# A change to a kernel

A Trainium2 kernel in raw Bass. Each change is traced through the code before it is run; then its result is given, and at the end why.

## The inputs

From the reference program:

~~~python
kernel_name = 'mk_flamingo_gated_d2_seqx_r4_f86d08'
~~~

The reference program's inputs, by name, type and shape:

~~~text
x: float32 [16, 100, 256]
ctx_768: float32 [16, 361, 192]
g_xattn: float32 [2]
g_ffn: float32 [2]
L0_xattn_Wq: float32 [256, 256]
L0_xattn_bq: float32 [256]
L0_xattn_Wk: float32 [192, 256]
L0_xattn_bk: float32 [256]
L0_xattn_Wv: float32 [192, 256]
L0_xattn_bv: float32 [256]
L0_xattn_W1: float32 [256, 512]
L0_xattn_b1: float32 [512]
L0_xattn_W2: float32 [512, 256]
L0_xattn_b2: float32 [256]
L0_ffn_Wq: float32 [256, 512]
L0_ffn_bq: float32 [512]
L0_ffn_bn_gamma: float32 [64]
L0_ffn_bn_beta: float32 [64]
L0_ffn_sub_key0: float32 [32, 32]
L0_ffn_sub_key1: float32 [32, 32]
L0_ffn_expert_down: float32 [256, 256]
L0_ffn_expert_up: float32 [256, 256]
L1_xattn_Wq: float32 [256, 512]
L1_xattn_Wk: float32 [192, 512]
L1_xattn_Wv: float32 [192, 512]
L1_xattn_Wo: float32 [512, 256]
L1_xattn_bo: float32 [256]
L1_ffn_w1: float32 [8, 256, 1024]
L1_ffn_w2: float32 [8, 1024, 256]
~~~

## The kernel

This version passes the check below. Parts that the changes do not touch are left out, as marked.

~~~python
from contextlib import ExitStack
import concourse.bass as bass
from concourse import mybir
F32 = mybir.dt.float32
BF16 = mybir.dt.bfloat16
F32R = mybir.dt.float32r
ALU = mybir.AluOpType
ACT = mybir.ActivationFunctionType
AX = mybir.AxisListType
B, S, D = 16, 100, 256
M, DC = 361, 192
DT = DC - 128
MP = M + 1
KEY0, VAL0, KEY1, VAL1 = (slice(0, 256), slice(256, 512), slice(512, 1024), slice(1024, 1536))
H0, D0 = 16, 16
H1, D1 = 8, 64
HID = 512
MSTART = [0, 128, M - 128]
OVERLAP = 2 * 128 - MSTART[2]
TOP, NKEY, NEXP = 4, 32, 256
WK = B * 4
EPS = 1e-5
TINY = 1e-24
def program(nc, x, ctxT, g_xattn, g_ffn, Wq0, bq0, Wk0, bk0, Wv0, bv0, W1, b1, W2, b2, Wqf, bqf, gamma, beta,
            key0, key1, downT, up, Wq1, Wk1, Wv1, Wo1, bo1, w1T, w2, out):
    with ExitStack() as stack:
        def sb(name, shape, dt=F32):
            return stack.enter_context(nc.sbuf_tensor(name, shape, dt))
        def sem(name):
            return stack.enter_context(nc.semaphore(name))
# ... lines 31 to 40 left out
        wctx = sb("wctx", [128, 4, 1536], F32R)
        bq0s = sb("bq0s", [128, 2]); bk0s = sb("bk0s", [128, 2]); bqfs = sb("bqfs", [128, 4])
        bv0b = sb("bv0b", [128, D]); bv0m = sb("bv0m", [128, D])
        b1b = sb("b1b", [S, HID]); b2b = sb("b2b", [S, D]); bo1b = sb("bo1b", [S, D])
        gb2 = sb("gb2", [S, D]); gbo = sb("gbo", [S, D])
        gate = sb("gate", [128, 4]); tgate = sb("tgate", [128, 4])
        gam = sb("gam", [128, 1]); bet = sb("bet", [128, 1])
        keys = sb("keys", [128, NKEY])
# ... lines 49 to 52 left out
        negupper = sb("negupper", [128, 1])
        headmask1 = sb("headmask1", [128, 2])
        ones4 = sb("ones4", [128, 4])
        lastmask = sb("lastmask", [128, 1])
# ... lines 57 to 59 left out
        xs = sb("xs", [S, B, D])
        hidden = sb("hidden", [S, B, NEXP])
        qall = sb("qall", [128, 4, B * S])
        qstat = sb("qstat", [128, 4, B, 6])
# ... lines 64 to 66 left out
        stat = sb("stat", [S, 2, 6]); mv = sb("mv", [S, 2, 2]); rstd = sb("rstd", [S, 2, 1]); vare = sb("vare", [S, 2, 1])
        xl = sb("xl", [S, 2, D]); xT = sb("xT", [128, 2, S]); xT2 = sb("xT2", [128, 2, S])
        mx = sb("mx", [S, H0]); parts = sb("parts", [S, 2, 96], BF16); mxb = sb("mxb", [96, 2, 8, S], BF16)
        oTp = sb("oTp", [128, 4, S]); rden = sb("rden", [S, H0]); o = sb("o", [S, HID]); oT = sb("oT", [128, 4, S])
        early = stack.enter_context(ExitStack())
        def sb1(name, shape, dt=F32):
            return early.enter_context(nc.sbuf_tensor(name, shape, dt))
        wq0 = sb1("wq0", [128, 2, D])
        w1s = sb1("w1s", [128, 2, HID]); w2s = sb1("w2s", [128, 4, D]); wqf = sb1("wqf", [128, 2, HID])
        downs = sb1("downs", [128, 2, NEXP])
        e1 = sb1("e1", [128, 4, D]); e2 = sb1("e2", [128, 4, D])
        qT = sb1("qT", [128, 2, S]); qm = sb1("qm", [128, 2, 2, S])
        qhi = sb1("qhi", [128, 2, 2, S], F32R); qlo = sb1("qlo", [128, 2, 2, S], F32R)
        khi = sb1("khi", [128, 2, MP], F32R); klo = sb1("klo", [128, 2, MP], F32R)
        qstack = sb1("qstack", [96, 2, 2, 4, 2, S], F32R); kstack = sb1("kstack", [96, 2, 2, 4, MP], F32R)
# ... lines 82 to 89 stand in the diff
        st_full = [sem(f"st_full{i}") for i in range(2)]
        st_free = [sem(f"st_free{i}") for i in range(2)]
        o_full = sem("o_full"); o_free = sem("o_free")
        tail_full = sem("tail_full"); tail_free = sem("tail_free")
        ln1_stat = sem("ln1_stat"); ln1_var = sem("ln1_var"); ln1_eps = sem("ln1_eps"); ln1_rstd = sem("ln1_rstd"); xl1_ready = sem("xl1_ready")
# ... lines 95 to 101 stand in the diff
        def need(eng, s, value):
            if not isinstance(value, int) or value > 0:
                eng.wait_ge(s, value)
        NEXT = ["k0", "k1", "xT", "q"]
        RING = ["v0", "v1", "v2", "prod", "s0", "s1", "s2", "k0", "s3", "s4", "s5", "xT", "s6", "s7", "k1", "q", "s8", "s9", "s10",
                "s11", "s12", "s13", "s14", "s15"]
        ST = ["m0"] + [f"t{i}" for i in range(6)] + ["m1"] + [f"t{i}" for i in range(6, 12)]
        TAIL = ["nat", "oT", "h", "hT", "y", "x2T", "down", "qf"]
        def ring(name, b):
            if isinstance(b, int) and b < 0:
                return NEXT.index(name), 0
            order = RING if not isinstance(b, int) or b < B - 1 else [n for n in RING if n not in NEXT]
            i = order.index(name)
            return i % 4, b * (len(RING) // 4) + i // 4 + 1
        def stb(name, b):
# ... lines 117 to 120 left out
        def steps(eng, step):
            step(0, 0, True, False, True)
            with eng.Fori(0, (B - 2) // 2) as i:
                step(i * 2 + 1, 1, True, True, True)
                step(i * 2 + 2, 0, True, True, True)
            step(B - 1, 1, True, True, False)
            step(B, 0, False, True, False)
        chunk = [slice(m, m + 128) for m in MSTART]
        PASSES = [(0, 0), (0, 1), (1, 0), (2, 2), (3, 3)]
        def split_hi(act, n, loaded_sem, hi):
            act.wait_ge(loaded_sem, 48 * n + 48)
            nc.scalar.activation(cparts[:, 0, :], ctx[:, 0, :], ACT.Identity).then_inc(hi, 1)
            nc.scalar.activation(cparts[:, 3, :], ctx[:, 1, :], ACT.Identity).then_inc(hi, 1)
        def split_lo(pool, n, hi, lo):
            pool.wait_ge(hi, 2 * n + 2)
            nc.gpsimd.tensor_tensor(cparts[:, 1, :], ctx[:, 0, :], cparts[:, 0, :].bitcast(F32), ALU.subtract).then_inc(lo, 1)
        def split_mix(dve, n, hi, mix):
            dve.wait_ge(hi, 2 * n + 2)
            nc.vector.scalar_tensor_tensor(cparts[:, 2, :], cparts[:, 3, :].bitcast(F32), negupper[:], ctx[:, 1, :], ALU.mult,
                                           ALU.add).then_inc(mix, 1)
        def load_context(eng, b, done):
            eng.dma_start(ctx[:, 0, 0:M], ctxT[b, 0:128, :]).then_inc(done, 16)
            for i in range(2):
                eng.dma_start(ctx[64 * i:64 * i + 64, 1, 0:M], ctxT[b, 128:DC, :]).then_inc(done, 16)
        wstage = qall[:].rearrange("p c n -> p (c n)")[:, 0:2 * 1536].rearrange("p (k n) -> p k n", k=2)
# ... lines 146 to 180 stand in the diff
                    for a, part in enumerate((khi, khi, klo)):
                        for q in range(4):
                            sp.dma_start(kstack[32 * a:32 * a + 32, p, :, q, :].bitcast(F32),
                                         part[32 * q:32 * q + 32, :, :].bitcast(F32)).then_inc(kstack_loaded, 16)
                    sp.wait_ge(q_lo, b + 1)
                    for a, part in enumerate((qhi, qlo, qhi)):
                        for q in range(4):
                            sp.dma_start(qstack[32 * a:32 * a + 32, p, :, q, :, :].bitcast(F32),
                                         part[32 * q:32 * q + 32, :, :, :].bitcast(F32)).then_inc(qstack_loaded, 16)
                def next_context(b):
                    sp.wait_ge(ctx_lo, b)
                    sp.wait_ge(ctx_mix, b)
                    load_context(sp, b, ctx_loaded)
                def step(b, p, two_more):
                    bk, n = ring("prod", b)
                    sp.wait_ge(ring_full[bk], n + 1)
                    load_experts(b + 1)
                    if two_more:
                        next_context(b + 2)
# ... lines 200 to 211 stand in the diff
                    nc.gpsimd.memset(t[:], 0.0).then_inc(zeroed, 1)
                for t in (quads, ones4, lastmask, v0):
                    nc.gpsimd.memset(t[:], 1.0).then_inc(zeroed, 1)
                nc.gpsimd.memset(headmask1[:], D1 ** -0.5).then_inc(zeroed, 1)
                nc.gpsimd.memset(ctx[:, :, M:MP], 0.0).then_inc(padded, 1)
                nc.gpsimd.memset(negupper[:], -1.0).then_inc(zeroed, 1)
                nc.gpsimd.memset(negones[:], -1.0).then_inc(consts_ready, 1)
                nc.gpsimd.memset(half[:], -0.5).then_inc(consts_ready, 1)
                nc.gpsimd.memset(eps[:], EPS).then_inc(consts_ready, 1)
                pool.wait_ge(zeroed, 11)
                done = [0]
                def select(ap, pattern, base, op, fill, cm=1):
                    done[0] += 1
                    nc.gpsimd.affine_select(out=ap, in_=ap, compare_op=op, fill=fill, base=base, pattern=pattern,
                                            channel_multiplier=cm).then_inc(selected, 1)
                    pool.wait_ge(selected, done[0])
                for t in (ident, identb):
                    select(t[:], [[-1, 128]], 0, ALU.not_equal, 1.0)
                for off in (0, 64, -64):
                    select(samedim[:], [[-1, 128]], off, ALU.not_equal, 1.0 / 8)
                for off in (0, -32):
                    select(partmask[:], [[-1, 8]], off, ALU.not_equal, 1.0)
                for t, n in ((headmask1, 2), (ones4, 4)):
                    select(t[:], [[-128 // n, n]], 0, ALU.is_ge, 0.0)
                    select(t[:], [[128 // n, n]], 128 // n - 1, ALU.is_ge, 0.0, cm=-1)
                select(quads[:], [[-32, 4], [-16, 2]], 0, ALU.is_ge, 0.0)
                select(quads[:], [[32, 4], [16, 2]], 15, ALU.is_ge, 0.0, cm=-1)
                for i in range(2):
                    nc.gpsimd.tensor_tensor(quads[:, i, :], quads[:, i, :], quads[:, i + 2, :], ALU.add).then_inc(halves, 1)
                pool.wait_ge(halves, 2)
                nc.gpsimd.tensor_tensor(pairmask[:], quads[:, 0, :], quads[:, 1, :], ALU.add).then_inc(halves, 1)
                pool.wait_ge(halves, 3)
# ... lines 244 to 255 stand in the diff
                    pool.wait_ge(ln1_eps, b + 1)
                    nc.gpsimd.tensor_tensor(rstd[:, 0, :], vare[:, 0, :], half[0:S, :], ALU.pow).then_inc(ln1_rstd, 1)
                def bias_residual(b):
                    pool.wait_ge(xl1_ready, b + 1)
                    nc.gpsimd.tensor_tensor(xs[:, b, :], xs[:, b, :], gb2[:], ALU.add).then_inc(biased, 1)
                def mask_queries(b):
                    bk, n = ring("q", b - 1)
                    pool.wait_ge(ring_free[bk], n + 1)
                    nc.gpsimd.tensor_tensor(
                        qm[:], qT[:].unsqueeze(2).broadcast_to([128, 2, 2, S]),
                        pairmask[:].unsqueeze(1).unsqueeze(3).broadcast_to([128, 2, 2, S]), ALU.mult).then_inc(q_masked, 1)
                    pool.wait_ge(q_hi, b + 1)
                    nc.gpsimd.tensor_tensor(qlo[:], qm[:], qhi[:].bitcast(F32), ALU.subtract).then_inc(q_lo, 1)
                def step(b, p, attn, after, more):
                    if more:
                        root1(b + 1)
                        split_lo(pool, b + 1, ctx_hi, ctx_lo)
                    if after:
                        t = b - 1
                        pool.wait_ge(ln2_var, t + 1)
                        nc.gpsimd.tensor_tensor(vare[:, 1, :], mv[:, 1, 1:2], eps[:], ALU.add).then_inc(ln2_eps, 1)
                        pool.wait_ge(ln2_eps, t + 1)
                        nc.gpsimd.tensor_tensor(rstd[:, 1, :], vare[:, 1, :], half[0:S, :], ALU.pow).then_inc(ln2_rstd, 1)
                    if more:
                        bias_residual(b + 1)
# ... lines 281 to 296 stand in the diff
                    nc.scalar.activation(dst, src, func).then_inc(tail_free, 1)
                def round_keys(b, c):
                    bk, n = ring(f"k{c}", b - 1)
                    act.wait_ge(ring_full[bk], n + 1)
                    nc.scalar.activation(khi[:, c, :], bank(bk, MP), ACT.Identity, bias=bk0s[:, c:c + 1]).then_inc(k_hi, 1)
                def drain_xT(b):
                    bk, n = ring("xT", b - 1)
                    act.wait_ge(ring_full[bk], n + 1)
                    nc.scalar.activation(xT[:], bank(bk, 2, S), ACT.Copy).then_inc(ring_free[bk], 1)
                def round_queries(b):
                    act.wait_ge(q_masked, b + 1)
                    nc.scalar.activation(qhi[:], qm[:], ACT.Identity).then_inc(q_hi, 1)
                def step(b, p, attn, after, more):
                    t = b - 1
                    if after:
                        drain_tail("oT", t, oT[:, 0:2, :], bank(7, 2, S))
                    if more:
                        bk, n = ring("v2", b)
                        act.wait_ge(ring_full[bk], n + 1)
                        split_hi(act, b + 1, ctx_loaded, ctx_hi)
# ... lines 317 to 321 left out
                        round_keys(b + 1, 1)
                    if after:
                        drain_tail("x2T", t, xT2[:], bank(7, 2, S))
                        drain_tail("down", t, hidden[:, t, :], bank(7, NEXP, parts=S))
                    def exponentials(*chunks):
                        for i in chunks:
                            sb_, n = stb(f"t{i}", b)
                            act.wait_ge(st_full[sb_], n + 1)
                            nc.scalar.activation(prob[:, i // 3 % 2, i % 3, :, :], bank(4 + sb_, 4, S), ACT.Exp,
                                                 scale=D0 ** -0.5).then_inc(st_free[sb_], 1)
                    if attn:
                        exponentials(0, 1)
                    if more:
                        round_queries(b + 1)
                    if attn:
# ... lines 337 to 360 stand in the diff
                    nc.vector.bn_stats(stat[:, k, :], xs[:, b, :]).then_inc(stat_sem, 1)
                    dve.wait_ge(stat_sem, b + 1)
                    carry()
                    nc.vector.bn_aggr(mv[:, k, :], stat[:, k, :]).then_inc(var_sem, 1)
                def norm_apply(b, k, rstd_sem, ready):
                    dve.wait_ge(rstd_sem, b + 1)
                    nc.vector.tensor_scalar(xl[:, k, :], xs[:, b, :], mv[:, k, 0:1], rstd[:, k, :], ALU.subtract,
                                            ALU.mult).then_inc(ready, 1)
                def key_remainder(b, c):
                    bk, n = ring(f"k{c}", b - 1)
                    dve.wait_ge(k_hi, 2 * b + c + 1)
                    nc.vector.scalar_tensor_tensor(klo[:, c, :], bank(bk, MP), bk0s[:, c:c + 1], khi[:, c, :].bitcast(F32),
                                                   ALU.add, ALU.subtract).then_inc(ring_free[bk], 1)
                def bias_queries(b):
                    bk, n = ring("q", b - 1)
                    dve.wait_ge(ring_full[bk], n + 1)
                    nc.vector.tensor_tensor(qT[:], bank(bk, 2, S), bq0s[:].unsqueeze(2).broadcast_to([128, 2, S]),
                                            ALU.add).then_inc(ring_free[bk], 1)
                def step(b, p, attn, after, more):
                    t = b - 1
                    def drain_values(mc):
# ... lines 382 to 384 left out
                        if mc < 2:
                            nc.vector.tensor_tensor(v0[:, mc, :, 0:D0], src, bv0b[:].rearrange("p (h d) -> p h d", h=H0),
                                                    ALU.add).then_inc(ring_free[bk], 1)
                        else:
                            nc.vector.scalar_tensor_tensor(v0[:, mc, :, 0:D0], src, lastmask[:],
                                                           bv0m[:].rearrange("p (h d) -> p h d", h=H0), ALU.mult,
# ... lines 391 to 395 left out
                    def split(c):
# ... lines 397 to 401 left out
                        nc.vector.tensor_tensor(parts[:, c, 32:40], mx[:, 8 * c:8 * c + 8], parts[:, c, 0:8],
                                                ALU.subtract).then_inc(parts_ready, 1)
                    def spread(c):
                        k, n = stb(f"m{c}", b)
                        dve.wait_ge(st_full[k], n + 1)
                        nc.vector.tensor_tensor(mxb[:, c, :, :],
                                                bank(4 + k, S, parts=96, dt=BF16).unsqueeze(1).broadcast_to([96, 8, S]),
                                                partmask[:].unsqueeze(2).broadcast_to([96, 8, S]), ALU.mult).then_inc(st_free[k], 1)
                    if attn:
                        drain_values(0)
                    if after:
# ... lines 413 to 416 left out
                        nc.vector.tensor_tensor(o[:, 0:D].rearrange("p (h d) -> p h d", h=H0), nat[:, :, 0:D0],
                                                rden[:].unsqueeze(2).broadcast_to([S, H0, D0]), ALU.mult).then_inc(tail_free, 1)
# ... lines 419 to 421 left out
                    if more:
                        norm(b + 1, 0, ln1_stat, ln1_var, ln1_rstd, xl1_ready)
# ... lines 424 to 426 left out
                    if after:
                        dve.wait_ge(tail_full, tail("h", t) + 1)
                        nc.vector.tensor_tensor(h[:], bank(7, HID, parts=S), b1b[:], ALU.add).then_inc(tail_free, 1)
                    if more:
                        split_mix(dve, b + 1, ctx_hi, ctx_mix)
                        norm_apply(b + 1, 0, ln1_rstd, xl1_ready)
                    if attn:
                        maxima(2)
                    if attn:
                        bk, n = ring("prod", b)
                        dve.wait_ge(ring_full[bk], n + 1)
                        if isinstance(b, int) and b == 0:
# ... lines 439 to 448 left out
                    if after:
                        dve.wait_ge(tail_full, tail("y", t) + 1)
                        dve.wait_ge(biased, t + 1)
                        nc.vector.scalar_tensor_tensor(xs[:, t, :], bank(7, D, parts=S), tgate[0:S, 0:1], xs[:, t, :],
                                                       ALU.mult, ALU.add).then_inc(tail_free, 1)
                        dve.wait_ge(tail_free, tail("y", t) + 1)
                        norm(t, 1, ln2_stat, ln2_var, ln2_rstd, xl2_ready)
# ... lines 456 to 467 left out
                    if attn:
                        maxima(8)
                        maxima(9)
                    if attn:
                        for i in range(10, 16):
                            maxima(i)
                        split(1)
                        spread(1)
                    if after:
                        dve.wait_ge(tail_full, tail("qf", t) + 1)
                        nc.vector.tensor_tensor(qall[:, :, bass.ts(t, S)], bank(7, 4, S), bqfs[:].unsqueeze(2).broadcast_to([128, 4, S]),
                                                ALU.add).then_inc(tail_free, 1)
                    if after:
                        dve.wait_ge(tail_free, tail("qf", t) + 1)
# ... lines 482 to 498 stand in the diff
                    bk, n = ring(name, b)
                    need(pe, ring_free[bk], n)
                    for j in range(len(pairs)):
                        lhs, rhs = pairs[j]
                        last = nc.tensor.matmul(dst(bk), lhs, rhs, start=j == 0, stop=j == len(pairs) - 1)
                    last.then_inc(ring_full[bk], 1)
                def keys(b, c):
                    pe.wait_ge(ctx_lo, b + 1)
                    pe.wait_ge(ctx_mix, b + 1)
                    cols = slice(KEY0.start + 128 * c, KEY0.start + 128 * c + 128)
                    project(f"k{c}", b - 1, lambda k: bank(k, MP), [(wctx[:, w, cols], cparts[:, x, :]) for w, x in PASSES])
                def transpose_x(b):
                    bk, n = ring("xT", b - 1)
                    need(pe, ring_free[bk], n)
                    pe.wait_ge(xl1_ready, b + 1)
# ... lines 514 to 516 left out
                def queries(b):
# ... lines 518 to 521 left out
                    for mo in range(2):
                        for k in range(2):
                            last = nc.tensor.matmul(bank(bk, 2, S)[:, mo, :], wq0[:, k, 128 * mo:128 * mo + 128], xT[:, k, :],
                                                    start=k == 0, stop=k == 1)
                    last.then_inc(ring_full[bk], 1)
                def step(b, p, attn, after, more):
# ... lines 528 to 542 left out
                    def tscores(i):
                        g, mc = divmod(i, 3)
                        c = g // 2
                        hs = slice(4 * (g % 2), 4 * (g % 2) + 4)
# ... lines 547 to 569 left out
                    def values_of(mc):
                        project(f"v{mc}", b, lambda k: bank(k, D), [(cparts[:, x, chunk[mc]], wctx[:, w, VAL0]) for w, x in PASSES])
                    def expert_product(mo):
                        bk, n = ring("prod", b)
                        if mo == 0:
                            pe.wait_ge(e_loaded, 32 * b + 32)
# ... lines 576 to 581 left out
                    def product_queries(half_):
                        for mo in (2 * half_, 2 * half_ + 1):
                            for k in range(2):
                                last = nc.tensor.matmul(bank(7, 4, S)[:, mo, :], wqf[:, k, 128 * mo:128 * mo + 128], xT2[:, k, :],
# ... lines 586 to 608 left out
                    if after:
                        open_tail("h")
                        for k in range(2):
                            last = nc.tensor.matmul(bank(7, HID, parts=S), oT[:, k, :], w1s[:, k, :], start=k == 0, stop=k == 1)
# ... lines 613 to 624 left out
                    if more:
                        keys(b + 1, 0)
                    if attn:
                        scores(5)
                    if after:
                        open_tail("y")
                        for k in range(4):
                            last = nc.tensor.matmul(bank(7, D, parts=S), hT[:, k, :], w2s[:, k, :], start=k == 0, stop=k == 3)
# ... lines 633 to 635 left out
                    if more:
                        transpose_x(b + 1)
                        keys(b + 1, 1)
# ... lines 639 to 650 left out
                    if after:
                        open_tail("down")
                        for k in range(2):
                            last = nc.tensor.matmul(bank(7, NEXP, parts=S), xT2[:, k, :], downs[:, k, :], start=k == 0, stop=k == 1)
# ... lines 655 to 664 left out
                            tscores(i)
                            values(i - 2)
                        values(4)
                    if after:
                        open_tail("qf")
                        product_queries(0)
                    if attn:
                        put_parts(1)
                    if after:
                        product_queries(1).then_inc(tail_full, 1)
                    if attn:
                        values(5)
                        for i in range(6, 12):
                            tscores(i)
                            if i >= 8:
# ... lines 680 to 688 stand in the diff
        agg = sb("agg", [128, 4, 2]); mean = sb("mean", [128, 1]); dev = sb("dev", [128, 4]); spreads = sb("spreads", [128, 4])
        varq = sb("varq", [128, 1]); rstdq = sb("rstdq", [128, 1]); qscale = sb("qscale", [128, 1]); qshift = sb("qshift", [128, 1])
        keysq = sb("keysq", [128, NKEY]); keyn = sb("keyn", [128, 1]); keyr = sb("keyr", [128, 1])
        keyd = sb("keyd", [128, 128]); keyT = sb("keyT", [128, 128])
        ups = sb("ups", [128, 2, D]); wq1 = sb("wq1", [128, 2, HID]); wo1 = sb("wo1", [128, 4, D])
        weights_loaded = sem("weights_loaded"); agg_ready = sem("agg_ready"); mean_summed = sem("mean_summed"); bn_step = sem("bn_step")
        spread_summed = sem("spread_summed"); varq_ready = sem("varq_ready"); rstdq_ready = sem("rstdq_ready")
        rstdq_eps = sem("rstdq_eps"); keyn_ready = sem("keyn_ready"); keyr_ready = sem("keyr_ready"); keyd_ready = sem("keyd_ready")
        keyT_full = sem("keyT_full"); gelu_done = sem("gelu_done")
        with nc.Block() as block:
            @block.sync
            def _(sp):
                for w, src in ((ups, up), (wq1, Wq1), (wo1, Wo1)):
                    sp.dma_start(w[:], src.rearrange("(k p) n -> p k n", p=128)).then_inc(weights_loaded, 16)
                sp.wait_ge(weights_loaded, 3 * 16)
# ... lines 704 to 724 left out
            def _(dve):
# ... lines 726 to 735 left out
                then(nc.vector.tensor_scalar(dev[:], agg[:, :, 0], mean[:], None, ALU.subtract))
                then(nc.vector.tensor_tensor(dev[:], dev[:], dev[:], ALU.mult))
                then(nc.vector.tensor_tensor(spreads[:], dev[:], agg[:, :, 1], ALU.add))
                then(nc.vector.tensor_tensor(keysq[:], keys[:], keys[:], ALU.mult))
# ... lines 740 to 745 left out
                for i in range(4):
                    q = slice(32 * i, 32 * i + 32)
                    nc.vector.tensor_scalar(keyd[q, q], keys[q, :], keyr[q, :], None, ALU.mult).then_inc(keyd_ready, 1)
                dve.wait_ge(rstdq_ready, 1)
                then(nc.vector.tensor_tensor(qscale[:], rstdq[:], gam[:], ALU.mult))
                then(nc.vector.tensor_tensor(mean[:], mean[:], qscale[:], ALU.mult))
                then(nc.vector.tensor_tensor(qshift[:], bet[:], mean[:], ALU.subtract))
# ... lines 753 to 763 left out
        ctx3_loaded = sem("ctx3_loaded"); ctx3_hi = sem("ctx3_hi"); ctx3_lo = sem("ctx3_lo"); ctx3_mix = sem("ctx3_mix")
        filled = sem("filled"); stored = sem("stored"); negmax_ready = sem("negmax_ready")
        a_full = [sem(f"a_full{i}") for i in range(4)]
        a_free = [sem(f"a_free{i}") for i in range(4)]
        t_full = sem("t_full"); t_free = sem("t_free"); pv_full = sem("pv_full"); pv_free = sem("pv_free")
        f_full = sem("f_full"); f_free = sem("f_free"); r_full = sem("r_full"); r_free = sem("r_free")
        ln3_stat = sem("ln3_stat"); ln3_var = sem("ln3_var"); ln3_eps = sem("ln3_eps"); ln3_rstd = sem("ln3_rstd"); xl3_ready = sem("xl3_ready")
        ln4_stat = sem("ln4_stat"); ln4_var = sem("ln4_var"); ln4_eps = sem("ln4_eps"); ln4_rstd = sem("ln4_rstd"); xl4_ready = sem("xl4_ready")
        biased3 = sem("biased3"); rden1_ready = sem("rden1_ready")
        qn_ready = sem("qn_ready"); qsq_ready = sem("qsq_ready"); rn_ready = sem("rn_ready"); expo_ready = sem("expo_ready")
        top_ready = sem("top_ready"); floor_set = sem("floor_set"); marked_ready = sem("marked_ready"); kept_ready = sem("kept_ready")
        den_ready = sem("den_ready"); rdn_ready = sem("rdn_ready"); prb_ready = sem("prb_ready"); outer_ready = sem("outer_ready")
        halved = sem("halved"); wt_ready = sem("wt_ready"); beyond_ready = sem("beyond_ready"); wt_whole = sem("wt_whole"); gw_ready = sem("gw_ready")
# ... lines 777 to 781 left out
        def f3(name, b):
            if not isinstance(b, int):
                return 7 + 5 * b + F3.index(name)
            uses = [(s, n) for s in range(-2, B) for n in F3 if (s < B - 2 if n in ("n2", "sc") else -1 <= s < B - 1)]
# ... lines 786 to 788 left out
        def steps(eng, step):
# ... lines 790 to 792 left out
            with eng.Fori(1, B - 2) as b:
                step(b, True, True, True, True)
            step(B - 2, True, True, True, False)
            step(B - 1, True, True, False, False)
            step(B, False, True, False, False)
        with nc.Block() as block:
            @block.sync
            def _(sp):
                def store(t):
                    sp.wait_ge(r_free, r3("out", t) + 1)
                    sp.dma_start(out[t], xs[:, t, :]).then_inc(stored, 16)
# ... lines 804 to 809 left out
                with sp.Fori(1, B - 1) as b:
                    next_context(b + 1)
                    store(b - 1)
                store(B - 2)
                store(B - 1)
                sp.wait_ge(stored, 16 * B)
            @block.gpsimd
            def _(pool):
# ... lines 818 to 823 left out
                def step(b, attn, after, mix, choose):
                    t, m, f = b - 1, b + 1, b + 2
                    if choose:
                        pool.wait_ge(qn_ready, f + 1)
                        nc.gpsimd.tensor_tensor(qsq[:], qn[:], qn[:], ALU.mult).then_inc(qsq_ready, 1)
                    if attn:
                        pool.wait_ge(xl3_ready, b + 1)
                        nc.gpsimd.tensor_tensor(xs[:, b, :], xs[:, b, :], gbo[:], ALU.add).then_inc(biased3, 1)
# ... lines 832 to 846 left out
            def _(act):
# ... lines 848 to 851 left out
                def step(b, attn, after, mix, choose):
                    t, m, f = b - 1, b + 1, b + 2
                    if choose:
                        nc.scalar.activation(qn[:], qall[:, :, bass.ts(f, S)], ACT.Identity, scale=qscale[:],
# ... lines 856 to 862 left out
                    if attn:
                        for c in range(2, 4):
                            drain(f"k{c}", b, kT1[:, c, :], lambda k: bank(k, M))
                        for mc in range(2):
                            drain(f"v{mc}", b, v1[:, mc, :, :], lambda k: bank(k, H1, D1), ACT.Identity)
                        drain("v2", b, v1[:, 2, :, :], lambda k: bank(k, H1, D1), ACT.Identity, scale=lastmask[:])
# ... lines 869 to 904 left out
            def _(dve):
# ... lines 906 to 908 left out
                def norm(b, k, stat_sem, var_sem):
                    carry()
                    nc.vector.bn_stats(stat[:, k, :], xs[:, b, :]).then_inc(stat_sem, 1)
                    dve.wait_ge(stat_sem, b + 1)
                    carry()
                    nc.vector.bn_aggr(mv[:, k, :], stat[:, k, :]).then_inc(var_sem, 1)
                def norm_apply(b, k, rstd_sem, ready):
                    dve.wait_ge(rstd_sem, b + 1)
                    nc.vector.tensor_scalar(xl[:, k, :], xs[:, b, :], mv[:, k, 0:1], rstd[:, k, :], ALU.subtract,
                                            ALU.mult).then_inc(ready, 1)
                def step(b, attn, after, mix, choose):
                    t, m, f = b - 1, b + 1, b + 2
                    if after:
# ... lines 922 to 924 left out
                        nc.vector.tensor_tensor(o[:].rearrange("p (h d) -> p h d", h=H1), bank(5, H1, D1, parts=S),
                                                rden1[:].unsqueeze(2).broadcast_to([S, H1, D1]), ALU.mult).then_inc(pv_free, 1)
                    if mix:
                        dve.wait_ge(marked_ready, 16 * m + 16)
                        dve.wait_ge(expo_ready, m + 1)
                        nc.vector.scalar_tensor_tensor(kept[:], marked[:, :, 0:NKEY], TAKEN / 2, expo[:], ALU.is_ge,
                                                       ALU.mult).then_inc(kept_ready, 1)
# ... lines 932 to 936 left out
                        nc.vector.tensor_tensor(prb[:].rearrange("p h s k -> p (h s) k"), kept[:], rdn[:].unsqueeze(2).broadcast_to([S, 16, NKEY]),
                                                ALU.mult).then_inc(prb_ready, 1)
                        dve.wait_ge(prb_ready, m + 1)
                    if attn:
                        k, n = a3("q", b)
                        dve.wait_ge(a_full[k], n + 1)
                        nc.vector.tensor_tensor(qz1[:], bank(k, 4, S).unsqueeze(2).broadcast_to([128, 4, 2, S]),
                                                headmask1[:].unsqueeze(1).unsqueeze(3).broadcast_to([128, 4, 2, S]),
                                                ALU.mult).then_inc(a_free[k], 1)
                    if mix:
                        nc.vector.tensor_tensor(outer[:].rearrange("p h (i j) -> p h i j", i=8),
                                                prb[:, :, 0, 0:8].unsqueeze(3).broadcast_to([S, 8, 8, NKEY]),
                                                prb[:, :, 1, :].unsqueeze(2).broadcast_to([S, 8, 8, NKEY]), ALU.mult).then_inc(outer_ready, 1)
                        nc.vector.reduce_sum(beyond[:], prb[:, :, 0, 8:NKEY], AX.XY).then_inc(beyond_ready, 1)
                    if after:
                        dve.wait_ge(r_full, r3("y", t) + 1)
                        dve.wait_ge(biased3, t + 1)
                        nc.vector.scalar_tensor_tensor(xs[:, t, :], bank(7, D, parts=S), tgate[0:S, 1:2], xs[:, t, :], ALU.mult,
                                                       ALU.add).then_inc(r_free, 1)
                        dve.wait_ge(r_free, r3("y", t) + 1)
                        norm(t, 1, ln4_stat, ln4_var)
# ... lines 958 to 976 left out
                    if mix:
# ... lines 978 to 981 left out
                        nc.vector.tensor_tensor(gw[:], wt[:], hidden[:, m, :], ALU.mult).then_inc(gw_ready, 1)
                    maxima(2, 3)
                    if mix:
                        dve.wait_ge(f_full, f3("y2", b) + 1)
                        nc.vector.scalar_tensor_tensor(xs[:, m, :], bank(6, D, parts=S), tgate[0:S, 2:3], xs[:, m, :], ALU.mult,
                                                       ALU.add).then_inc(f_free, 1)
                        dve.wait_ge(f_free, f3("y2", b) + 1)
                        norm(m, 0, ln3_stat, ln3_var)
                    maxima(4)
                    if choose:
                        dve.wait_ge(f_full, f3("sc", b) + 1)
                        dve.wait_ge(rn_ready, f + 1)
                        nc.vector.tensor_tensor(score[:, :, 0:NKEY], bank(6, 16, NKEY, parts=S), rn[:].unsqueeze(2).broadcast_to([S, 16, NKEY]),
                                                ALU.mult).then_inc(f_free, 1)
# ... lines 996 to 1002 left out
                    if after:
                        dve.wait_ge(r_full, r3("out", t) + 1)
                        nc.vector.scalar_tensor_tensor(xs[:, t, :], bank(7, D, parts=S), tgate[0:S, 3:4], xs[:, t, :], ALU.mult,
# ... lines 1006 to 1021 left out
            def _(pe):
                def step(b, attn, after, mix, choose):
# ... lines 1024 to 1030 left out
                    def keys_of(c):
                        project(f"k{c}", lambda k: bank(k, MP), [(wctx[:, w, KEY1.start + 128 * c:KEY1.start + 128 * c + 128], cparts[:, x, :]) for w, x in PASSES])
                    def values_of(mc):
                        project(f"v{mc}", lambda k: bank(k, HID), [(cparts[:, x, chunk[mc]], wctx[:, w, VAL1]) for w, x in PASSES])
# ... lines 1035 to 1153 left out
_INS = ["x", "ctxT", "g_xattn", "g_ffn", "L0_xattn_Wq", "L0_xattn_bq", "L0_xattn_Wk", "L0_xattn_bk", "L0_xattn_Wv", "L0_xattn_bv",
        "L0_xattn_W1", "L0_xattn_b1", "L0_xattn_W2", "L0_xattn_b2", "L0_ffn_Wq", "L0_ffn_bq", "L0_ffn_bn_gamma", "L0_ffn_bn_beta",
        "L0_ffn_sub_key0", "L0_ffn_sub_key1", "downT", "L0_ffn_expert_up", "L1_xattn_Wq", "L1_xattn_Wk", "L1_xattn_Wv",
        "L1_xattn_Wo", "L1_xattn_bo", "w1T", "w2"]
def kernel(**inputs):
# ... lines 1159 to 1166 left out
    laid["downT"] = laid["L0_ffn_expert_down"].T
    laid["w1T"] = laid["L1_ffn_w1"].transpose(0, 2, 1).reshape(B, 128, 4, D)
    laid["w2"] = laid["L1_ffn_w2"].reshape(B, 128, 4, D)
# ... lines 1170 to 1175 left out
    args.append(nc.dram_tensor("out_0", (B, S, D), _mybir.dt.float32, kind="ExternalOutput").ap())
# ... lines 1177 to 1179 left out
~~~

## The check

Each version is built for the chip and then run in the instruction-level simulator with its race detector on. The run must end, and the outputs must be finite and agree with the reference within bounds. A version can fail by a data race, a semaphore race, a deadlock, NaN or inf, wrong values, a read of memory that it has not written, or a refusal by the build. The simulator fills memory that was never written with NaN and refuses most reads of bytes that still belong to an earlier tile. The race detector takes semaphore waits and drains, with what follows from them, as order. Queue order serves between TensorE's matmuls and transposes, except in the row-tile case below; on another engine it does not order a compute instruction's write after an earlier compute instruction's read, whatever the distance. It also counts as data races, when nothing orders them, two engines on one PSUM bank and 32-partition quadrant, reads included; two matmuls from different row tiles of one tiling mode into one bank and quadrant; and two Pool instructions in which different Q7 cores both read or both write the same 16 partitions, the cores being counted from each operand's start partition. A wait on an engine's compute instruction covers its earlier compute instructions. Most reads of SBUF or PSUM bytes last written under another tensor's name are refused, padding included.

## Change 1, to the kernel above

~~~diff
--- before.py
+++ after.py
@@ -82,8 +82,8 @@
         v0 = sb1("v0", [128, 3, H0, 32])
         prob = sb1("prob", [128, 2, 3, 4, S])
         h = sb1("h", [S, HID]); hT = sb1("hT", [128, 4, S])
-        loaded = sem("loaded"); x_loaded = sem("x_loaded"); ctx_loaded = sem("ctx_loaded"); e_loaded = sem("e_loaded")
-        late_loaded = sem("late_loaded")
+        first_loaded = sem("first_loaded"); loaded = sem("loaded"); x_loaded = sem("x_loaded"); ctx_loaded = sem("ctx_loaded"); e_loaded = sem("e_loaded")
+        late_loaded = sem("late_loaded"); mlp_loaded = sem("mlp_loaded"); rest_loaded = sem("rest_loaded")
         zeroed = sem("zeroed"); selected = sem("selected"); gates_ready = sem("gates_ready"); consts_ready = sem("consts_ready")
         ring_full = [sem(f"ring_full{i}") for i in range(4)]
         ring_free = [sem(f"ring_free{i}") for i in range(4)]
@@ -95,7 +95,7 @@
         ln2_stat = sem("ln2_stat"); ln2_var = sem("ln2_var"); ln2_eps = sem("ln2_eps"); ln2_rstd = sem("ln2_rstd"); xl2_ready = sem("xl2_ready")
         q_masked = sem("q_masked"); q_hi = sem("q_hi"); q_lo = sem("q_lo"); k_hi = sem("k_hi")
         qstack_loaded = sem("qstack_loaded"); kstack_loaded = sem("kstack_loaded"); padded = sem("padded")
-        wparts_ready = sem("wparts_ready"); wstage_loaded = sem("wstage_loaded"); halves = sem("halves")
+        wparts_ready = sem("wparts_ready"); wstage_loaded = [sem(f"wstage_loaded{i}") for i in range(2)]; halves = sem("halves")
         ctx_hi = sem("ctx_hi"); ctx_lo = sem("ctx_lo"); ctx_mix = sem("ctx_mix")
         biased = sem("biased"); parts_hi = sem("parts_hi"); parts_ready = sem("parts_ready")
         rden_ready = sem("rden_ready"); qstat_done = sem("qstat_done"); mul_done = sem("mul_done")
@@ -146,35 +146,26 @@
         with nc.Block() as block:
             @block.sync
             def _(sp):
-                sp.dma_start(xs[:], x.rearrange("b s d -> s b d")).then_inc(x_loaded, 16)
+                sp.dma_start(xs[:, 0:2, :], x[0:2].rearrange("b s d -> s b d")).then_inc(x_loaded, 16)
                 def load_experts(b):
                     sp.dma_start(e1[:], w1T[b]).then_inc(e_loaded, 16)
                     sp.dma_start(e2[:], w2[b]).then_inc(e_loaded, 16)
-                sp.dma_start(wq0[:], Wq0.rearrange("(k p) n -> p k n", p=128)).then_inc(loaded, 16)
+                def load_context_weights(stage, *weights):
+                    for cols, w in weights:
+                        sp.dma_start(wstage[:, 0, cols], w[0:128, :]).then_inc(wstage_loaded[stage], 16)
+                        for i in range(2):
+                            sp.dma_start(wstage[64 * i:64 * i + 64, 1, cols], w[128:DC, :]).then_inc(wstage_loaded[stage], 16)
+                load_context_weights(0, (KEY0, Wk0), (VAL0, Wv0))
                 load_context(sp, 0, ctx_loaded)
-                for cols, w in ((KEY0, Wk0), (VAL0, Wv0), (KEY1, Wk1), (VAL1, Wv1)):
-                    sp.dma_start(wstage[:, 0, cols], w[0:128, :]).then_inc(wstage_loaded, 16)
-                    for i in range(2):
-                        sp.dma_start(wstage[64 * i:64 * i + 64, 1, cols], w[128:DC, :]).then_inc(wstage_loaded, 16)
-                sp.dma_start(bq0s[:], bq0).then_inc(loaded, 16)
-                sp.dma_start(bk0s[:], bk0).then_inc(loaded, 16)
-                sp.dma_start(bqfs[:], bqf).then_inc(loaded, 16)
-                sp.dma_start(bv0b[:], bv0.partition_broadcast(128)).then_inc(loaded, 16)
-                sp.dma_start(b1b[:], b1.partition_broadcast(S)).then_inc(loaded, 16)
-                sp.dma_start(b2b[:], b2.partition_broadcast(S)).then_inc(loaded, 16)
+                sp.dma_start(wq0[:], Wq0.rearrange("(k p) n -> p k n", p=128)).then_inc(first_loaded, 16)
+                sp.dma_start(bq0s[:], bq0).then_inc(first_loaded, 16)
+                sp.dma_start(bk0s[:], bk0).then_inc(first_loaded, 16)
                 sp.dma_start(gate[:, 0:2], g_xattn.partition_broadcast(128)).then_inc(loaded, 16)
                 sp.dma_start(gate[:, 2:4], g_ffn.partition_broadcast(128)).then_inc(loaded, 16)
+                sp.dma_start(bv0b[:], bv0.partition_broadcast(128)).then_inc(loaded, 16)
+                sp.dma_start(b2b[:], b2.partition_broadcast(S)).then_inc(loaded, 16)
+                sp.dma_start(bo1b[:], bo1.partition_broadcast(S)).then_inc(loaded, 16)
                 load_experts(0)
-                sp.dma_start(w1s[:], W1.rearrange("(k p) n -> p k n", p=128)).then_inc(loaded, 16)
-                sp.dma_start(w2s[:], W2.rearrange("(k p) n -> p k n", p=128)).then_inc(loaded, 16)
-                sp.dma_start(wqf[:], Wqf.rearrange("(k p) n -> p k n", p=128)).then_inc(loaded, 16)
-                sp.dma_start(downs[:], downT.rearrange("(k p) n -> p k n", p=128)).then_inc(loaded, 16)
-                sp.dma_start(bo1b[:], bo1.partition_broadcast(S)).then_inc(loaded, 16)
-                for i in range(4):
-                    sp.dma_start(keys[32 * i:32 * i + 32, :], (key0, key1)[i % 2]).then_inc(late_loaded, 16)
-                for i in range(2):
-                    sp.dma_start(gam[64 * i:64 * i + 64, :], gamma.rearrange("(p a) -> p a", a=1)).then_inc(late_loaded, 16)
-                    sp.dma_start(bet[64 * i:64 * i + 64, :], beta.rearrange("(p a) -> p a", a=1)).then_inc(late_loaded, 16)
                 def load_stacks(b, p):
                     bk, n = ring("k1", b - 1)
                     sp.wait_ge(ring_free[bk], n + 1)
@@ -200,12 +191,26 @@
                     load_stacks(b + 1, 1 - p)
                 next_context(1)
                 load_stacks(0, 0)
+                load_context_weights(1, (KEY1, Wk1), (VAL1, Wv1))
+                sp.dma_start(b1b[:], b1.partition_broadcast(S)).then_inc(mlp_loaded, 16)
+                sp.dma_start(bqfs[:], bqf).then_inc(mlp_loaded, 16)
+                sp.dma_start(w1s[:], W1.rearrange("(k p) n -> p k n", p=128)).then_inc(mlp_loaded, 16)
+                sp.dma_start(w2s[:], W2.rearrange("(k p) n -> p k n", p=128)).then_inc(mlp_loaded, 16)
+                sp.dma_start(downs[:], downT.rearrange("(k p) n -> p k n", p=128)).then_inc(mlp_loaded, 16)
+                sp.dma_start(wqf[:], Wqf.rearrange("(k p) n -> p k n", p=128)).then_inc(mlp_loaded, 16)
+                sp.dma_start(xs[:, 2:B, :], x[2:B].rearrange("b s d -> s b d")).then_inc(rest_loaded, 16)
+                for i in range(4):
+                    sp.dma_start(keys[32 * i:32 * i + 32, :], (key0, key1)[i % 2]).then_inc(late_loaded, 16)
+                for i in range(2):
+                    sp.dma_start(gam[64 * i:64 * i + 64, :], gamma.rearrange("(p a) -> p a", a=1)).then_inc(late_loaded, 16)
+                    sp.dma_start(bet[64 * i:64 * i + 64, :], beta.rearrange("(p a) -> p a", a=1)).then_inc(late_loaded, 16)
                 with sp.Fori(0, (B - 2) // 2) as i:
                     step(i * 2, 0, True)
                     step(i * 2 + 1, 1, True)
                 step(B - 2, 0, False)
                 sp.wait_ge(late_loaded, 8 * 16)
-            NLOADED = 14 * 16
+            NFIRST, NLOADED, NMLP = 3 * 16, 5 * 16, 6 * 16
+            STAGES = [slice(0, 512), slice(512, 1536)]
             @block.gpsimd
             def _(pool):
                 for t in (ident, identb, samedim, parts, partmask):
@@ -244,12 +249,6 @@
                 select(negupper[:], [[0, 1]], -64, ALU.is_ge, 0.0)
                 select(lastmask[:], [[0, 1]], -OVERLAP, ALU.is_ge, 0.0)
                 select(v0[:, 2, :, :].rearrange("p h d -> p (h d)"), [[0, H0 * 32]], -OVERLAP, ALU.is_ge, 0.0)
-                pool.wait_ge(loaded, NLOADED)
-                pool.wait_ge(gates_ready, 1)
-                nc.gpsimd.tensor_scalar(gb2[:], b2b[:], tgate[0:S, 0:1], None, ALU.mult).then_inc(consts_ready, 1)
-                nc.gpsimd.tensor_scalar(gbo[:], bo1b[:], tgate[0:S, 1:2], None, ALU.mult).then_inc(consts_ready, 1)
-                nc.gpsimd.tensor_scalar(bv0m[:], bv0b[:], lastmask[:], None, ALU.mult).then_inc(consts_ready, 1)
-                pool.wait_ge(consts_ready, 6)
                 def root1(b):
                     pool.wait_ge(ln1_var, b + 1)
                     nc.gpsimd.tensor_tensor(vare[:, 0, :], mv[:, 0, 1:2], eps[:], ALU.add).then_inc(ln1_eps, 1)
@@ -281,16 +280,23 @@
                         mask_queries(b + 1)
                 split_lo(pool, 0, ctx_hi, ctx_lo)
                 root1(0)
+                mask_queries(0)
+                pool.wait_ge(loaded, NLOADED)
+                pool.wait_ge(gates_ready, 1)
+                nc.gpsimd.tensor_scalar(gb2[:], b2b[:], tgate[0:S, 0:1], None, ALU.mult).then_inc(consts_ready, 1)
+                nc.gpsimd.tensor_scalar(gbo[:], bo1b[:], tgate[0:S, 1:2], None, ALU.mult).then_inc(consts_ready, 1)
+                nc.gpsimd.tensor_scalar(bv0m[:], bv0b[:], lastmask[:], None, ALU.mult).then_inc(consts_ready, 1)
+                pool.wait_ge(consts_ready, 6)
                 bias_residual(0)
-                mask_queries(0)
                 steps(pool, step)
             @block.scalar
             def _(act):
-                act.wait_ge(loaded, NLOADED)
-                nc.scalar.activation(tgate[:], gate[:], ACT.Tanh).then_inc(gates_ready, 1)
-                act.wait_ge(wstage_loaded, 12 * 16)
-                nc.scalar.activation(wctx[:, 0, :], wstage[:, 0, :], ACT.Identity).then_inc(wparts_ready, 1)
-                nc.scalar.activation(wctx[:, 2, :], wstage[:, 1, :], ACT.Identity).then_inc(wparts_ready, 1)
+                def round_weights(stage):
+                    cols = STAGES[stage]
+                    act.wait_ge(wstage_loaded[stage], 6 * 16)
+                    nc.scalar.activation(wctx[:, 0, cols], wstage[:, 0, cols], ACT.Identity).then_inc(wparts_ready, 1)
+                    nc.scalar.activation(wctx[:, 2, cols], wstage[:, 1, cols], ACT.Identity).then_inc(wparts_ready, 1)
+                round_weights(0)
                 act.wait_ge(padded, 1)
                 def drain_tail(name, b, dst, src, func=ACT.Copy):
                     act.wait_ge(tail_full, tail(name, b) + 1)
@@ -337,24 +343,30 @@
                         exponentials(*range(2, 12))
                         act.wait_ge(o_full, b + 1)
                         nc.scalar.activation(oTp[:], bank(6, 4, S), ACT.Copy).then_inc(o_free, 1)
+                    if isinstance(b, int) and b == 0:
+                        round_weights(1)
                 split_hi(act, 0, ctx_loaded, ctx_hi)
+                act.wait_ge(first_loaded, NFIRST)
                 for c in range(2):
                     round_keys(0, c)
                 drain_xT(0)
                 round_queries(0)
+                act.wait_ge(loaded, NLOADED)
+                nc.scalar.activation(tgate[:], gate[:], ACT.Tanh).then_inc(gates_ready, 1)
                 steps(act, step)
             @block.vector
             def _(dve):
                 def carry():
                     nc.vector.memset(scratch[:], 0.0)
                 dve.wait_ge(x_loaded, 16)
-                dve.wait_ge(loaded, NLOADED)
-                dve.wait_ge(consts_ready, 6)
-                dve.wait_ge(selected, 16)
-                dve.wait_ge(wparts_ready, 2)
-                nc.vector.tensor_tensor(wctx[:, 1, :], wstage[:, 0, :], wctx[:, 0, :].bitcast(F32), ALU.subtract).then_inc(wparts_ready, 1)
-                nc.vector.tensor_tensor(wctx[0:64, 3, :], wstage[0:64, 1, :], wctx[0:64, 2, :].bitcast(F32),
-                                        ALU.subtract).then_inc(wparts_ready, 1)
+                dve.wait_ge(consts_ready, 3)
+                def weight_remainders(stage):
+                    cols = STAGES[stage]
+                    dve.wait_ge(wparts_ready, 4 * stage + 3)
+                    nc.vector.tensor_tensor(wctx[:, 1, cols], wstage[:, 0, cols], wctx[:, 0, cols].bitcast(F32),
+                                            ALU.subtract).then_inc(wparts_ready, 1)
+                    nc.vector.tensor_tensor(wctx[0:64, 3, cols], wstage[0:64, 1, cols], wctx[0:64, 2, cols].bitcast(F32),
+                                            ALU.subtract).then_inc(wparts_ready, 1)
                 nc.vector.memset(wctx[64:128, 3, :].bitcast(F32), 0.0).then_inc(wparts_ready, 1)
                 def norm(b, k, stat_sem, var_sem, rstd_sem, ready):
                     carry()
@@ -482,17 +494,25 @@
                         carry()
                         for c in range(4):
                             nc.vector.bn_stats(qstat[:, c, t, :], qall[:, c, bass.ts(t, S)]).then_inc(qstat_done, 1)
+                    if isinstance(b, int) and b == 0:
+                        weight_remainders(1)
+                        dve.wait_ge(mlp_loaded, NMLP)
+                        dve.wait_ge(rest_loaded, 16)
+                norm(0, 0, ln1_stat, ln1_var, ln1_rstd, xl1_ready)
+                weight_remainders(0)
                 split_mix(dve, 0, ctx_hi, ctx_mix)
-                norm(0, 0, ln1_stat, ln1_var, ln1_rstd, xl1_ready)
                 norm_apply(0, 0, ln1_rstd, xl1_ready)
+                dve.wait_ge(first_loaded, NFIRST)
                 for c in range(2):
                     key_remainder(0, c)
                 bias_queries(0)
+                dve.wait_ge(loaded, NLOADED)
+                dve.wait_ge(consts_ready, 6)
+                dve.wait_ge(selected, 16)
                 steps(dve, step)
             @block.tensor
             def _(pe):
-                pe.wait_ge(loaded, NLOADED)
-                pe.wait_ge(consts_ready, 6)
+                pe.wait_ge(consts_ready, 3)
                 pe.wait_ge(selected, 16)
                 pe.wait_ge(wparts_ready, 5)
                 def project(name, b, dst, pairs):
@@ -680,9 +700,12 @@
                                 values(i - 2)
                         values(10)
                         values(11)
+                    if isinstance(b, int) and b == 0:
+                        pe.wait_ge(mlp_loaded, NMLP)
                 for c in range(2):
                     keys(0, c)
                 transpose_x(0)
+                pe.wait_ge(first_loaded, NFIRST)
                 queries(0)
                 steps(pe, step)
         early.close()
~~~

### Trace

1. The diff, hunk by hunk:
 - Semaphores: new `first_loaded`, `mlp_loaded`, `rest_loaded`; `wstage_loaded` becomes a list of two.
 - SP prologue: `xs` is loaded in two parts (`0:2` first), the context weights go through `load_context_weights` in two stages, and the other weights are regrouped.
 - SP after `load_stacks(0, 0)`: stage 1 of `wstage`, the MLP weights, `xs[:, 2:B, :]`, then keys, gam and bet.
 - Constants: `NFIRST`, `NLOADED`, `NMLP`, `STAGES`.
 - Pool: the `gb2`, `gbo`, `bv0m` block moves behind `mask_queries(0)`.
 - ACT: `round_weights(stage)`; the `tgate` Tanh moves behind `round_queries(0)`; `round_weights(1)` ends step 0.
 - DVE: the leading waits shrink to `x_loaded` and `consts_ready >= 3`. `weight_remainders` is split in two, `norm` moves ahead, and `selected >= 16` moves behind `bias_queries(0)`.
 - PE: the leading waits are `consts_ready` 3, `selected` 16, `wparts_ready` 5. `first_loaded` comes before `queries(0)`, and `mlp_loaded` at the end of step 0.

2. Do the load counts match? `first_loaded` takes wq0, bq0s and bk0s, so 48 = `NFIRST`. `loaded` takes two gate loads, bv0b, b2b and bo1b, so 80 = `NLOADED`. `mlp_loaded` takes b1b, bqfs, w1s, w2s, downs and wqf, so 96 = `NMLP`. The sum 3 + 5 + 6 equals the old 14. Each `wstage` stage issues 2 weights times 3 DMAs, 96, which is `6 * 16`. Every wait asks for a full total, and the Trainium skill's DMA page says only the full count means that all data landed.

3. `wparts_ready`: stage 0 has two ACT increments and the DVE memset, so `4 * 0 + 3` = 3 needs all three; two remainders give 5, which is PE's wait. Stage 1 adds two from ACT, giving 7 = `4 * 1 + 3`. No other increment can stand in for a missing one. The staged columns 0:512 are KEY0 and VAL0, and 512:1536 are KEY1 and VAL1, with no gap.

4. Is `wstage` still in use when `qall` is written over it? `wstage` is a view of `qall`, flat columns 0 to 3071. The first `qall` write is in step 1 at t = 0, after `dve.wait_ge(tail_full, tail("qf", t) + 1)`. DVE has by then also passed `dve.wait_ge(tail_free, tail("y", t) + 1)` on its own instruction issued after `weight_remainders(1)`, which covers those reads. ACT's reads are covered by the wait for 7. The stage 1 DMAs write columns disjoint from stage 0. Closed.

5. `xs[:, 2:B, :]`: step 0 calls `norm(1, ...)`, inside the first part. Step 1 calls `norm(2, ...)`, after `dve.wait_ge(rest_loaded, 16)` at the end of step 0. Pool's `bias_residual(2)` waits for `xl1_ready` 3, which DVE posts after that wait. PE's w1s, w2s, downs and wqf are first used with `after`, in step 1, behind `pe.wait_ge(mlp_loaded, NMLP)`. DVE's b1b and bqfs are likewise first used in step 1. Closed.

6. Could the new order deadlock? `load_stacks(0, 0)` waits for `ring_free` of k1, hence for DVE's `key_remainder(0, 1)`, which needs `first_loaded` and `k_hi`; those loads are issued earlier. It also needs `q_lo` 1, from Pool's `mask_queries(0)`, now ahead of Pool's wait on `loaded` and `gates_ready`. ACT posts `gates_ready` after `round_queries(0)`, which needs `q_masked` from Pool's first half. `next_context(1)` needs `ctx_lo` and `ctx_mix` at 1, both in the prologues. Stage 1 loads are issued without waiting for step 0. No cycle appears.

7. DVE's first waits: `dve.wait_ge(consts_ready, 3)`. The first three increments are Pool's memsets of negones, half and eps. The later three follow many Pool waits on `selected`, so they cannot meet this wait early. It covers Pool's earlier memsets, including `nc.gpsimd.memset(negupper[:], -1.0)`. It covers no `affine_select`, since all selects come later on Pool.

8. Which early DVE instruction reads a selected constant? The new DVE order is `norm(0, ...)`, `weight_remainders(0)`, `split_mix(0)`, `norm_apply(0)`. `split_mix` executes `nc.vector.scalar_tensor_tensor(cparts[:, 2, :], cparts[:, 3, :].bitcast(F32), negupper[:], ctx[:, 1, :], ...)`. Pool rewrites that operand with `select(negupper[:], [[0, 1]], -64, ALU.is_ge, 0.0)`. By count, 2 + 3 + 2 + 4 + 2 = 13 selects precede it, so it is the 14th increment of `selected`.

9. Does another path order the read after this write? `split_mix(0)` waits for `ctx_hi >= 2`, from ACT's `split_hi(0)`. ACT before that waits only for `wstage_loaded[0]`, `padded >= 1` and `ctx_loaded >= 48`. `padded` is posted by Pool's ctx memset, ahead of all selects. `weight_remainders(0)` waits for `wparts_ready` 3, from ACT and DVE itself. `norm(0, ...)` waits only for `ln1_stat`, DVE's own; its printed body has no `rstd_sem` wait. The first wait that reaches Pool past the selects is `norm_apply`'s `dve.wait_ge(rstd_sem, b + 1)`, directly after `split_mix(0)`. `dve.wait_ge(selected, 16)` is later still. The reverse direction is open too: Pool's select chain waits only for `zeroed`, `selected` and `halves`. Thus a DVE read and a Pool write of `negupper` in SBUF are unordered, whatever the timing. The old code had `selected` 16 ahead of this read.

10. Remaining places: PE keeps `selected` 16, so ident is safe. ctx padding reaches `split_mix` through ACT's `padded` wait and `ctx_hi`. `mask_queries(0)` uses pairmask on Pool itself after `halves` 3, and PE's queue is gated by `selected`. `lastmask` and `bv0m` on DVE are first used in step 0, behind `selected` 16 and `consts_ready` 6. bk0s and bq0s have `first_loaded` on DVE and ACT. No second fault is found here.

11. Weighing: counts, staging and liveness close. The one fault is the read of `negupper` in `split_mix(0)` against Pool's 14th select. If the read came early it would see -1 in the lower half as well and spoil the mix. The bytes were already written by the memset, so NaN is not expected. The race detector should report the missing order on any schedule, before an output is compared. The forecast is a data race.

Verdict before the run: it fails with a data race (chance of passing: 4 in 100).

### Result

The version failed with a data race.

~~~text
RaceCondition: Single-core race (core 0)
READ(negupper) without proper synchronization with prior op WRITE(negupper) which is Pool instruction #37, but this READ is only synchronized with Pool instructions through #19.
Prior Instruction I-336 :  PL TensorScalarAffineSelect wait:S[halves]>=3 out=[dt.float32@negupper_set:[[1, 128], [1, 1]]] in=[R[Pool_zero], dt.float32@negupper_set:[[1, 128], [1, 1]]] base=-64 pattern=[[0, 1]] channel_multiplier=1 compare_op=AluOpType.is_ge fill_value=nan  update:S[selected]++1
Current Instruction I-775 : DVE TensorScalarPtr wait:S[ctx_hi]>=2 out=[dt.float32r@cparts_set+724:[[1448, 128], [1, 362]]] in=[dt.float32@cparts_set+1086:[[1448, 128], [1, 362]], dt.float32@negupper_set:[[1, 128], [1, 1]], dt.float32@ctx_set+362:[[724, 128], [1, 362]]] op0=AluOpType.mult reverse0=False op1=AluOpType.add reverse1=False apply_transpose=False is_tensor_scalar_addr=False is_scalar_tensor_tensor=True is_tensor_tensor_scan=False negate_second_output=False  update:S[ctx_mix]++1
~~~

## Trying a fix

Steps 8 and 9 found this fault: I-336, Pool instruction #37, is the fourteenth select, writing `negupper`; I-775 is `split_mix(0)`, whose `ctx_hi` wait reaches Pool only through #19. DVE needs `selected` before that read.

~~~diff
--- before.py
+++ after.py
@@ -501,4 +501,5 @@
                 norm(0, 0, ln1_stat, ln1_var, ln1_rstd, xl1_ready)
                 weight_remainders(0)
+                dve.wait_ge(selected, 16)
                 split_mix(dve, 0, ctx_hi, ctx_mix)
                 norm_apply(0, 0, ln1_rstd, xl1_ready)
@@ -509,5 +510,4 @@
                 dve.wait_ge(loaded, NLOADED)
                 dve.wait_ge(consts_ready, 6)
-                dve.wait_ge(selected, 16)
                 steps(dve, step)
             @block.tensor
~~~

The count of 16 takes in the fourteenth select, so the read follows the write, and later DVE uses of the masks stay covered. The selects wait only for `zeroed`, `selected` and `halves`, none of them posted by DVE, so the moved wait adds no cycle. No count changes. The remaining risk is a second race in the reordered prologue, hidden until now; the printed lines show none. Chance of passing: 88 in 100.

The patched version passed the check.

The pass confirms that waiting for `selected` before `split_mix(0)` closes the race, and that no second fault shows in the simulator; the patched version was not run on a chip. One point of the try needs a correction: the `ctx_hi` wait is not what gives the order through #19. It reaches Pool through ACT's `padded` wait, which goes only to the `ctx` memset; DVE's own wait for `consts_ready` 3 reaches further, to the later `eps` memset. The patch cures the fault. It gives up the overlap of `split_mix(0)` with Pool's selects, and 16 also takes in the two selects after the fourteenth, on `lastmask` and `v0`. On DVE, `norm(0, ...)` and `weight_remainders(0)` stay ahead of the wait; the stage 1 loads, which SP issues after `next_context(1)` has waited for `ctx_mix`, come after it.

## Why change 1 failed

The deciding rule is the check's: a read on one engine needs order, by semaphore waits or drains and what follows from them, after the last earlier write on another, and order after an earlier write of the same bytes, here the memset, is not enough. Before the change `dve.wait_ge(selected, 16)` stood among DVE's leading waits and protected the read.

The Trainium skill's architecture page calls unsynced concurrent access to the same memory a real hazard. On a chip an early read would take -1 where partitions below 64 should hold 0, spoiling the mix. How often timing would permit that is not run.

The trace in hindsight. The forecast of a data race was right, and steps 8 and 9 decided it. The count in step 8 holds, and step 9 shows that `norm_apply`'s wait on `ln1_rstd` comes just too late. The patched version keeps the staged loads, the split rounding and the late `gates_ready`, so its pass supports the closures in steps 2 to 6 and 10 under the simulator. Step 5's first uses of the MLP weights rest partly on lines left out.

To carry over. When a prologue's leading semaphore waits are moved later to start work earlier, list every operand of each instruction now ahead of them, and see that other waits or drains still order it after the conflicting earlier accesses of other engines. For a read, follow the operand to its last earlier write, such as a select after the memset, rather than its first.
